# A change to a kernel

A Trainium2 kernel in raw Bass. Each change is traced through the code before it is run; then its result is given, and at the end why.

## The inputs

From the reference program:

~~~python
kernel_name = 'mk_macaron_d1_jaxref_r8_43d6f5'
~~~

The reference program's inputs, by name, type and shape:

~~~text
L0_attn_x: float32 [4, 1024, 256]
L0_attn_w_q: float32 [256, 256]
L0_attn_w_k: float32 [256, 256]
L0_attn_w_v: float32 [256, 256]
L0_attn_w_o: float32 [256, 256]
L0_attn_gate: float32 [1]
L0_attn_memories: float32 [4, 256, 256]
L0_attn_memory_norms: float32 [4, 256]
L0_ffn_w_gate: float32 [1024, 256]
L0_ffn_w_up: float32 [1024, 256]
L0_ffn_w_down: float32 [256, 1024]
~~~

## The kernel

This version passes the check below. Parts that the changes do not touch are left out, as marked.

~~~python
from contextlib import ExitStack
import concourse.bass as bass
from concourse import mybir
F32 = mybir.dt.float32
F32R = mybir.dt.float32r
BF16 = mybir.dt.bfloat16
ALU = mybir.AluOpType
ACT = mybir.ActivationFunctionType
AX = mybir.AxisListType
P = 128
B, S, D, F = 4, 1024, 256, 1024
HEADS, HD, MEM = 16, 16, 4
TOK = B * S
TILES = TOK // P
CT = 4
# ... lines 16 to 18 left out
FK = F // P
# ... lines 20 to 22 left out
BT = S // P
# ... lines 24 to 32 left out
class Tally:
    def __init__(self, sem, credit=0, step=1):
        self.sem, self.credit, self.step = sem, credit, step
    def after(self, i):
        return (i + (self.credit + 1)) * self.step
    def give(self, eng):
        if self.credit:
            eng.sem_inc(self.sem, self.credit * self.step)
# ... lines 41 to 52 left out
UNITS = [(qt, h, k0, min(k0 + CW, (qt + 1) * P))
         for qt in range(BT) for h in range(GH) for k0 in range(0, (qt + 1) * P, CW)]
# ... lines 55 to 60 left out
def timeline(next1, next2):
# ... lines 62 to 76 left out
    while walk2 or units < len(walk1):
# ... lines 78 to 89 left out
        if units < len(walk1) and not early and (not walk2 or ring[-RING] <= t or ready > ring[-RING]):
# ... lines 91 to 95 left out
            out.append(("scores1", ahead, u))
# ... lines 97 to 128 left out
RING_STEPS = ("scores1", "maxrows", "outT")
def numbered(groups, n):
    out = []
    for steps in groups:
        out.append([])
        for step, *a in steps:
# ... lines 135 to 139 left out
    return numbered([timeline(not last or g + 1 < GROUPS, not last or g + 2 < GROUPS) for g in range(GROUPS)], 0)
def count(turn_list):
    return sum(n is not None for steps in turn_list for _, _, n in steps)
PER_BATCH = count(turns(False))
# ... lines 144 to 149 stand in the diff
def ring_before(n):
    return next(k for k in range(n - 1, n - 2 * RING, -1) if ring_bank(k) == ring_bank(n))
def build(nc, x, wg, wu, wd, wq, wk, wv, wo, memT, norms, gate, out):
    ctx = ExitStack()
    with ctx:
# ... lines 155 to 166 left out
        v_dram = nc.dram_tensor("v_groups", [B, GROUPS, P, BT, GH * VW], F32, kind="Internal").ap()
        o_dram = nc.dram_tensor("o_groups", [B, GROUPS, P, BT, GH * HD], F32, kind="Internal").ap()
        X = sb("X", [P, TILES, D])
        wgs, wus = pair("wg", [P, DK, F]), pair("wu", [P, DK, F])
        wds = pair("wd", [P, FK, D])
# ... lines 172 to 187 left out
        with ExitStack() as att:
# ... lines 189 to 192 left out
            with ExitStack() as r:
                gT = pair("gT", [P, FK, CW], r)
                silu = sb("silu", [P, 2, CW], F32, r)
                gated = sb("gated", [P, 2, CW], F32, r)
                with ExitStack() as r2:
                    wqkvo_raw = sb("wqkvo_raw", [P, 4, DK, D], F32, r2)
                    memT_raw = sb("memT_raw", [P, MEM, DK, D], F32, r2)
                    wd_raw = sb("wd_raw", [P, FK, D], F32, r2)
# ... lines 201 to 207 left out
            with ExitStack() as r:
# ... lines 209 to 217 left out
                rawc = sb("rawc", [P, BT, MEM], F32, r)
                rinv = sb("rinv", [P, BT, MEM], F32, r)
# ... lines 220 to 225 left out
                coef = sb("coef", [P, BT, MEM], F32, r)
        with ExitStack() as r:
            Q, K, Vg = ([None] * GROUPS for _ in range(3))
            def slot(g):
                Q[g] = sb(f"Q{g}", [P, 2, GH, CW], BF16, r)
                K[g] = sb(f"K{g}", [P, GH, S], BF16, r)
                Vg[g] = sb(f"Vg{g}", [P, BT, GH * VW], F32, r)
# ... lines 233 to 236 left out
            Lg = sb("Lg", [P, 2, BT, GH * HD], F32, r)
# ... lines 238 to 246 left out
        x0_in, x1_in, xr_in = sem("x0_in"), sem("x1_in"), sem("xr_in")
# ... lines 248 to 251 left out
        wd_hi, wd_lo = sem("wd_hi"), sem("wd_lo")
# ... lines 253 to 275 left out
        ffn1, ffn2 = Ffn("1"), Ffn("2")
# ... lines 277 to 281 left out
        ph_done, rest_done = Tally(sem("ph_done")), Tally(sem("rest_done"), 4)
        pm_done, pl_done = Tally(sem("pm_done")), Tally(sem("pl_done"), 4)
        part_out = [Tally(sem(f"part_out{o}"), 1, 48) for o in range(2 * DK)]
        min_done, qe_done = Tally(sem("min_done")), Tally(sem("qe_done"))
        sf_done, sh_done, sl_done = Tally(sem("sf_done"), 2), Tally(sem("sh_done")), Tally(sem("sl_done"), 2)
        v_ready, v_free = Tally(sem("v_ready")), Tally(sem("v_free"))
        va_out = [Tally(sem(f"va_out{t}"), 1, 16) for t in range(CT)]
# ... lines 289 to 291 left out
        am_ready, am_done = Tally(sem("am_ready")), Tally(sem("am_done"), 2)
# ... lines 293 to 302 left out
        mrow_in = [Tally(sem(f"mrow_in{i}"), 1, 16 * 3) for i in range(2)]
        o_out, oT_ready = Tally(sem("o_out"), 1), Tally(sem("oT_ready"), 2)
        rden_done = Tally(sem("rden_done"))
        L_out = [Tally(sem(f"L_out{r}"), 1, 16) for r in range(2)]
        def apart(eng):
            eng.nop(nofuse=True)
        def dve_stats(dve, n, chunk):
            if not first(n):
                dve.wait_ge(mv_done, n * CT)
                dve.wait_ge(ve_done, n)
                apart(dve)
            for t in range(CT):
                dve.bn_stats(stats[:, t, :], X[:, chunk * CT + t, :]).then_inc(st_done, 1)
            for t in range(CT):
                dve.wait_ge(st_done, n * CT + (t + 1))
                apart(dve)
                dve.bn_aggr(mv[:, t, :], stats[:, t, :]).then_inc(mv_done, 1)
# ... lines 320 to 329 left out
        def dve_norm(dve, n, chunk):
            dve.wait_ge(rs_done, n + 1)
            if not first(n):
                dve.wait_ge(xTr_done, n * DK)
            for t in range(CT):
                dve.tensor_scalar(xn[:, t, :], X[:, chunk * CT + t, :], mv[:, t, 0:1], rstd[:, t:t + 1],
                                  ALU.subtract, ALU.mult).then_inc(xn_done, 1)
# ... lines 337 to 348 left out
        def dve_xT(dve, n):
            for k in range(DK):
                dve.wait_ge(xh_done, n * DK + (k + 1))
                dve.tensor_tensor(xT[1][:, k, :], bank[k][:, :], xT[0][:, k, :].bitcast(F32),
                                  ALU.subtract).then_inc(xl_done, 1)
# ... lines 354 to 360 left out
        def pe_ffn_up(pe, f, c, more, before=None):
            for j in range(FK):
                if before is not None:
                    before(j)
                i = c * FK + j
# ... lines 366 to 372 left out
        def pe_ffn_down(pe, f, c, t):
# ... lines 374 to 376 left out
            for j in range(FK):
                if t == 0:
                    pe.wait_ge(f.lo_done.sem, f.lo_done.after(c * FK + j))
                for n, (a, b) in enumerate(((0, 0), (0, 1), (1, 0))):
                    last = pe.matmul(dst, gT[a][:, j, t * P:(t + 1) * P], wds[b][:, j, :],
                                     start=j == 0 and n == 0, stop=j == FK - 1 and n == 2)
# ... lines 383 to 398 left out
        def pe_ffn(pe, f, c, n_next, between=None, before=None):
            pe_ffn_up(pe, f, c, n_next is not None, before)
            if before is not None:
                before(FK)
            if between is not None:
                between()
            if f.second and n_next is not None:
                pe_proj(pe, f, c + 1)
            for t in range(CT):
                if n_next is not None and t == (CT - 1 if f.second else 0):
                    pe_xT(pe, n_next)
                pe_ffn_down(pe, f, c, t)
        def act_ffn(act, f, c, n_next, between=None):
            def hi(j):
                i = c * FK + j
# ... lines 414 to 417 left out
            for j in range(FK):
                i = c * FK + j
# ... lines 420 to 424 left out
                if f.second and n_next is not None and j == 4:
                    act_proj(act, f, c + 1)
                if between is not None:
                    between(j)
            hi(FK - 1)
            if n_next is not None:
                act_xT(act, n_next)
# ... lines 432 to 435 left out
        def dve_proj_lo(dve, f, c):
            for k in range(DK):
                dve.wait_ge(f.oh.sem, f.oh.after(c * DK + k))
                dve.tensor_tensor(oT[1][:, k, :], bank[k][:, :], oT[0][:, k, :].bitcast(F32),
                                  ALU.subtract).then_inc(f.ol.sem, 1)
# ... lines 441 to 445 left out
        def dve_ffn(dve, f, c, n_next, next_chunk, between=None):
            for j in range(FK):
                i = c * FK + j
# ... lines 449 to 453 left out
                if n_next is not None and not f.second:
                    if j == 2:
                        if f is ffn1:
# ... lines 457 to 459 left out
                        dve_stats(dve, n_next, next_chunk)
                    if j == 5:
                        dve_norm(dve, n_next, next_chunk)
                if n_next is not None and f.second and j == 4:
                    dve_proj_lo(dve, f, c + 1)
                if between is not None:
                    between(j)
            if n_next is not None and f.second:
                dve_residual(dve, f, next_chunk, f.proj_at(c + 1), 1.0)
                dve.wait_ge(f.x_done.sem, f.x_done.after(f.proj_at(c + 1) + (CT - 1)))
                dve_stats(dve, n_next, next_chunk)
                dve_down(dve, f, c, (0, 1))
                dve_norm(dve, n_next, next_chunk)
                dve_down(dve, f, c, (2,))
                dve_xT(dve, n_next)
                dve_down(dve, f, c, (3,))
            elif n_next is not None:
                dve_xT(dve, n_next)
                if between is not None:
                    between(FK)
                dve_down(dve, f, c, range(CT))
            else:
                dve_down(dve, f, c, range(CT))
        def dve_down(dve, f, c, ts):
            for t in ts:
                i = f.down_at(c) + t
# ... lines 486 to 492 stand in the diff
                pool.tensor_tensor(gT[1][:, j, :], gated[:, j % 2, :], gT[0][:, j, :].bitcast(F32),
# ... lines 494 to 501 stand in the diff
        def v_bank(t):
            return bank[t // 2][:, (t % 2) * D:(t % 2 + 1) * D]
        ring_at = [bank[0], bank[1], bank[3]]
        def ring_done(b, n):
            return ring_free.after(b * PER_BATCH + (n + len(START)))
        block = ctx.enter_context(nc.Block())
        @block.sync
        def _(sp):
            x_v = x.rearrange("(n p) d -> p n d", p=P)
            out_v = out.rearrange("(n p) d -> p n d", p=P)
            sp.dma_start(X[:, 0:CT, :], x_v[:, 0:CT, :]).then_inc(x0_in, 16)
            for i in range(UP):
                cols = slice(i * UW, (i + 1) * UW)
                sp.dma_start(wg_raw[:, :, cols], wg[:, :, cols]).then_inc(up_in["wg"][i], 16)
                sp.dma_start(wu_raw[:, :, cols], wu[:, :, cols]).then_inc(up_in["wu"][i], 16)
            sp.dma_start(X[:, CT:2 * CT, :], x_v[:, CT:2 * CT, :]).then_inc(x1_in, 16)
            sp.dma_start(wd_raw[:, :, :], wd).then_inc(w_in["wd"], 16)
            for c in range(2, CHUNKS):
                sp.dma_start(X[:, c * CT:(c + 1) * CT, :], x_v[:, c * CT:(c + 1) * CT, :]).then_inc(xr_in, 16)
            sp.dma_start(nrm_raw[:, :, :], norms).then_inc(w_in["small"], 16)
            sp.dma_start(gate_sb[:, :], gate.partition_broadcast(P)).then_inc(w_in["small"], 16)
            for i, w in enumerate((wq, wk, wv, wo)):
                sp.dma_start(wqkvo_raw[:, i, :, :], w).then_inc(w_in["wqkvo"], 16)
            sp.dma_start(memT_raw[:, :, :, :], memT).then_inc(w_in["memT"], 16)
            for t in part_out + va_out:
                t.give(sp)
            def project_chunk(b, cc):
                k = b * 2 + cc
                for o in range(2 * DK):
                    dst = q_parts if o < DK else k_parts
                    for s, done in enumerate((ph_done, pm_done, pl_done)):
                        sp.wait_ge(done.sem, done.after(k * 4 + o))
                        sp.dma_start(dst[s, (o % DK) * P:(o % DK + 1) * P, bass.ds(b * S + cc * CW, CW)],
                                     part[s][:, o, :]).then_inc(part_out[o].sem, 16)
                for t in range(CT):
                    sp.wait_ge(v_free.sem, v_free.after(k * CT + t))
# ... lines 538 to 552 stand in the diff
                    v = parts[s, g * GH * HD:(g + 1) * GH * HD, bass.ds(b * S + t0, n)]
                    return v.rearrange("(h d) t -> d h t", h=GH)
                for i in range(6):
                    rows = slice(i * HD, (i + 1) * HD)
                    for qc in range(2):
# ... lines 558 to 563 stand in the diff
                    sp.wait_ge(done.sem, done.after(2 * G + i))
                    dst = Q[g][PARTS + s:PARTS + s + 1, i, :, :].rearrange("o h (t q) -> o (h t) q", q=P)
                    sp.dma_start(dst, mx_part[s][:, i, :]).then_inc(mrow_in[i].sem, 16)
            def core_turn(b, last=False):
                plan = turns(last)
                for g in range(GROUPS):
                    G = b * GROUPS + g
                    if not (last and g > 0):
                        if not first(G):
                            sp.wait_ge(pv_done.sem, pv_done.after(G * NQ - 1))
                        load(*after_groups(b, g, 3))
                    if not (last and g == GROUPS - 1):
                        max_rows(*after_groups(b, g, 1), 0)
                        max_rows(*after_groups(b, g, 1), 1)
# ... lines 578 to 584 stand in the diff
            max_rows(0, 0, 0)
            max_rows(0, 0, 1)
            with sp.Fori(0, B - 1) as b:
                core_turn(b)
            core_turn(B - 1, True)
            for t in L_out:
                sp.wait_ge(t.sem, t.after(2 * B - 1))
            def load_o(b, cc):
                for g in range(GROUPS):
                    sp.dma_start(o_in[:, :, g, :], o_dram[b, g, :, cc * CT:(cc + 1) * CT, :]).then_inc(ffn2.o_in.sem, 16)
            load_o(0, 0)
            sp.wait_ge(ffn2.oTr.sem, ffn2.oTr.after(DK - 1))
            load_o(0, 1)
            def ffn2_pair(b, last=False):
                for cc in range(2):
                    c = b * 2 + cc
                    if not last:
                        sp.wait_ge(ffn2.oTr.sem, ffn2.oTr.after((c + 1) * DK + (DK - 1)))
                        load_o(b + 1, cc)
                    sp.wait_ge(ffn2.x_done.sem, ffn2.x_done.after(ffn2.down_at(c) + (CT - 1)))
                    sp.dma_start(out_v[:, bass.ds(c * CT, CT), :],
                                 X[:, bass.ds(c * CT, CT), :]).then_inc(ffn2.stored, 16)
            with sp.Fori(0, B - 1) as b:
                ffn2_pair(b)
            ffn2_pair(B - 1, True)
            sp.wait_ge(ffn2.stored, 16 * CHUNKS)
        @block.gpsimd
        def _(pool):
# ... lines 613 to 618 left out
                               pattern=[[-1, P]], channel_multiplier=1).then_inc(consts, 1)
            tri = mask[:, S - P:S]
            pool.affine_select(out=tri, in_=tri, compare_op=ALU.is_ge, fill=MASKED, base=0,
                               pattern=[[-1, P]], channel_multiplier=1).then_inc(consts, 1)
            pool.wait_ge(consts, 4)
# ... lines 624 to 637 stand in the diff
            pool.wait_ge(ffn1.d_ready.sem, ffn1.d_ready.after(CHUNKS * CT - 1))
            pool.wait_ge(mwo_ready.sem, mwo_ready.after(DK * MEM - 1))
            pool.memset(va[:, :, :, HD:VW], 1.0).then_inc(va_ones, 1)
            pl_done.give(pool)
            sl_done.give(pool)
            def project_chunk(b, cc):
                k = b * 2 + cc
                if not first(k):
                    pool_rstd(pool, k + CHUNKS)
                def sig_lo(o):
                    pool.wait_ge(sh_done.sem, sh_done.after(k * DK + o))
                    pool.tensor_tensor(sig[1][:, o, cc * CW:(cc + 1) * CW], elu[:, o, :],
                                       sig[0][:, o, cc * CW:(cc + 1) * CW].bitcast(F32),
                                       ALU.subtract).then_inc(sl_done.sem, 1)
                for o in range(DK):
                    sig_lo(o)
                for o in range(2 * DK):
                    pool.wait_ge(pm_done.sem, pm_done.after(k * 4 + o))
                    pool.wait_ge(part_out[o].sem, part_out[o].after(k - 1))
                    apart(pool)
                    pool.tensor_tensor(part[2][:, o, :], rest[:, o, :], part[1][:, o, :],
                                       ALU.subtract).then_inc(pl_done.sem, 1)
            project_chunk(0, 0)
            project_chunk(0, 1)
            with pool.Fori(0, B - 1) as pb:
                project_chunk(pb + 1, 0)
                project_chunk(pb + 1, 1)
            pool.wait_ge(am_done.sem, am_done.after(2 * B * BT - 1))
            for t in part_out + va_out:
                pool.wait_ge(t.sem, t.after(2 * B - 1))
            for g in range(GROUPS):
                pool.memset(K[g][PARTS:ROWS, :, :], 1.0).then_inc(k_ones, 1)
            def core_maxrows(b, g, i, done):
                m = 2 * (b * GROUPS + g) + i
                pool.wait_ge(ring_free.sem, done)
                pool.wait_ge(mrow_in[i].sem, mrow_in[i].after(b * GROUPS + (g - 1)))
                apart(pool)
                pool.tensor_copy(mx_part[1][:, i, :], mx_rest[:, i, :]).then_inc(mm_done.sem, 1)
                pool.wait_ge(mm_done.sem, mm_done.after(m))
                pool.tensor_tensor(mx_part[2][:, i, :], mx_rest[:, i, :], mx_part[1][:, i, :],
                                   ALU.subtract).then_inc(ml_done.sem, 1)
# ... lines 679 to 685 left out
            def core_turn(b, last=False):
                plan = turns(last)
                for g in range(GROUPS):
                    G = b * GROUPS + g
                    for step, a, n in plan[g]:
                        if step == "scores2" and a[1]:
                            causal(G, a[0])
                        elif step == "maxrows":
                            core_maxrows(*after_groups(b, g, a[0]), a[1], ring_done(b, n))
            for step, a, n in START:
                if step == "maxrows":
                    core_maxrows(0, *a, ring_done(0, n))
            causal(0, 0)
            with pool.Fori(0, B - 1) as b:
                core_turn(b)
            core_turn(B - 1, True)
            pool_rstd(pool, 2 * CHUNKS)
            with pool.Fori(0, CHUNKS - 1) as c:
                pool_ffn(pool, ffn2, c, c + (2 * CHUNKS + 1))
            pool_ffn(pool, ffn2, CHUNKS - 1, None)
        @block.scalar
        def _(act):
            for t in (ffn1.silu_done, ffn2.silu_done):
                t.give(act)
            act.preload_act_table(ACT.Silu)
            def up_part(i):
                cols = slice(i * UW, (i + 1) * UW)
                for n, dst, src in (("wg", wgs, wg_raw), ("wu", wus, wu_raw)):
                    act.wait_ge(up_in[n][i], 16)
                    act.activation(dst[0][:, :, cols], src[:, :, cols], ACT.Copy).then_inc(up_hi, 1)
            def ffn_weights(j):
                if j < UP - 1:
                    up_part(j + 1)
                if j == 4:
                    act.wait_ge(w_in["wd"], 16)
# ... lines 721 to 728 stand in the diff
            def attention_weights(j):
                if j == 0:
                    act.wait_ge(w_in["wqkvo"], 64)
                if j < 4:
# ... lines 733 to 739 left out
            act_ffn(act, ffn1, CHUNKS - 1, CHUNKS, attention_weights)
# ... lines 741 to 746 left out
            def project_chunk(b, cc):
                k = b * 2 + cc
                if not first(k):
                    act_xT(act, k + CHUNKS)
                def high(o):
                    act.wait_ge(qk_ready.sem, qk_ready.after(k * 4 + o))
                    act.wait_ge(part_out[o].sem, part_out[o].after(k - 1))
                    act.activation(part[0][:, o, :], qk_bank[o], ACT.Copy).then_inc(ph_done.sem, 1)
                def middle(o):
                    act.wait_ge(rest_done.sem, rest_done.after(k * 4 + o))
                    act.activation(part[1][:, o, :], rest[:, o, :], ACT.Copy).then_inc(pm_done.sem, 1)
                def exp(o):
                    act.wait_ge(min_done.sem, min_done.after(k * DK + o))
                    act.activation(elu[:, o, :], elu[:, o, :], ACT.Exp).then_inc(qe_done.sem, 1)
                def sig_hi(o):
                    act.wait_ge(sf_done.sem, sf_done.after(k * DK + o))
                    act.activation(sig[0][:, o, cc * CW:(cc + 1) * CW], elu[:, o, :], ACT.Copy).then_inc(sh_done.sem, 1)
                high(0)
                exp(0)
                high(1)
                exp(1)
                sig_hi(0)
                middle(0)
                high(2)
                sig_hi(1)
                middle(1)
                high(3)
                middle(2)
                middle(3)
                for t in range(CT):
                    act.wait_ge(v_ready.sem, v_ready.after(k * CT + t // 2 * 2 + 1))
                    act.wait_ge(va_out[t].sem, va_out[t].after(k - 1))
                    if first(k) and t == 0:
                        act.wait_ge(va_ones, 1)
                    act.activation(va[:, t, :, 0:HD], v_bank(t).rearrange("p (h e) -> p h e", h=HEADS),
                                   ACT.Copy).then_inc(v_free.sem, 1)
            def act_project(b):
                for cc in range(2):
                    project_chunk(b, cc)
# ... lines 786 to 790 left out
                act.activation(rexp[:, :], rel[:, :], ACT.Exp, bias=rmax[:, 0:1],
                               accum_out=rsum[:, 0:1]).then_inc(rexp_done.sem, 1)
            act_project(0)
            with act.Fori(0, B - 1) as pb:
                act_project(pb + 1)
            p_done.give(act)
            o_out.give(act)
            act.wait_ge(am_done.sem, am_done.after(2 * B * BT - 1))
            def core_maxrows(b, g, i, n):
                m = 2 * (b * GROUPS + g) + i
                act.wait_ge(mT_ready.sem, mT_ready.after(m))
                act.wait_ge(mrow_in[i].sem, mrow_in[i].after(b * GROUPS + (g - 1)))
                act.activation(mx_part[0][:, i, :], ring_at[ring_bank(n)][0:MX, 0:P], ACT.Copy, scale=-1.0).then_inc(mh_done.sem, 1)
            def exps(G, i, pair):
                w = QUADS[i % NQ][2]
# ... lines 806 to 811 left out
            def core_turn(b, last=False):
                plan = turns(last)
                for g in range(GROUPS):
                    G = b * GROUPS + g
                    for step, a, n in plan[g]:
                        if step == "scores2":
                            exps(G, *a)
                        elif step == "maxrows":
                            core_maxrows(*after_groups(b, g, a[0]), a[1], n)
                        elif step == "pv" and a[0] in LAST_QUAD:
                            qc = LAST_QUAD.index(a[0])
                            act.wait_ge(pv_done.sem, pv_done.after(G * NQ + a[0]))
                            act.wait_ge(oT_ready.sem, oT_ready.after(2 * G + qc - 2))
                            act.activation(Osb[:, qc, :], bank[2][:, :], ACT.Copy).then_inc(o_out.sem, 1)
            for step, a, n in START:
                if step == "maxrows":
                    core_maxrows(0, *a, n)
            exps(0, 0, 0)
            exps(0, 0, 1)
            with act.Fori(0, B - 1) as b:
                core_turn(b)
            core_turn(B - 1, True)
            act.preload_act_table(ACT.Silu)
            act_proj(act, ffn2, 0)
            act_xT(act, 2 * CHUNKS)
            with act.Fori(0, CHUNKS - 1) as c:
                act_ffn(act, ffn2, c, c + (2 * CHUNKS + 1))
            act_ffn(act, ffn2, CHUNKS - 1, None)
        @block.vector
        def _(dve):
# ... lines 842 to 850 stand in the diff
                    dve.wait_ge(up_hi, 2 * i + n + 1)
                    dve.tensor_tensor(w[1][:, :, cols], raw[:, :, cols], w[0][:, :, cols].bitcast(F32),
                                      ALU.subtract).then_inc(up_lo, 1)
# ... lines 854 to 861 stand in the diff
            def attention_weights(j):
                if 1 <= j <= 4:
                    w = (wqs, wks, wvs, wos)[j - 1]
                    dve.wait_ge(sp_hi, j)
                    dve.tensor_tensor(w[1][:, :, :], wqkvo_raw[:, j - 1, :, :], w[0][:, :, :].bitcast(F32),
                                      ALU.subtract).then_inc(sp_lo, 1)
                if j == 6:
                    dve.wait_ge(sp_hi, 6)
                    dve.tensor_tensor(nrm[1][:, :, :], nrm_raw[:, :, :], nrm[0][:, :, :].bitcast(F32),
                                      ALU.subtract).then_inc(sp_lo, 1)
                    dve.tensor_tensor(memTs[1][:, :, :, :], memT_raw[:, :, :, :], memTs[0][:, :, :, :].bitcast(F32),
                                      ALU.subtract).then_inc(sp_lo, 1)
                if j == FK:
                    for i in range(DK * MEM):
                        dve.wait_ge(mwo_hi, i + 1)
                        at = (slice(None), i // MEM, slice((i % MEM) * D, (i % MEM + 1) * D))
                        dve.tensor_tensor(mwo[1][at], half(i % 2)[:, 0:D], mwo[0][at].bitcast(F32),
                                          ALU.subtract).then_inc(mwo_lo.sem, 1)
            mwo_lo.give(dve)
            dve_ffn(dve, ffn1, CHUNKS - 1, CHUNKS, 0, attention_weights)
# ... lines 882 to 888 left out
            for t in (rest_done, sf_done, am_done):
                t.give(dve)
            def project_chunk(b, cc):
                k = b * 2 + cc
                def low(o):
                    dve.wait_ge(ph_done.sem, ph_done.after(k * 4 + o))
                    dve.wait_ge(pl_done.sem, pl_done.after(k * 4 + (o - 4)))
                    dve.tensor_tensor(rest[:, o, :], qk_bank[o], part[0][:, o, :],
                                      ALU.subtract).then_inc(rest_done.sem, 1)
                def q_min(o):
                    dve.wait_ge(ph_done.sem, ph_done.after(k * 4 + o))
                    dve.wait_ge(sl_done.sem, sl_done.after(k * DK + (o - DK)))
                    apart(dve)
                    dve.tensor_scalar(elu[:, o, :], qk_bank[o], 0.0, None, ALU.min).then_inc(min_done.sem, 1)
                def q_elu(o):
                    dve.wait_ge(qe_done.sem, qe_done.after(k * DK + o))
                    dve.scalar_tensor_tensor(elu[:, o, :], qk_bank[o], 0.0, elu[:, o, :], ALU.max,
                                             ALU.add).then_inc(sf_done.sem, 1)
                q_min(0)
                low(0)
                q_min(1)
                q_elu(0)
                low(1)
                q_elu(1)
                low(2)
                low(3)
            def memory_weights(b):
# ... lines 916 to 922 left out
                dve.tensor_scalar(rawc[:, :, :], half(2)[:, 0:BT * MEM].rearrange("p (t m) -> p t m", m=MEM),
# ... lines 924 to 936 left out
                dve.tensor_tensor(coef[:, :, :], rinv[:, :, :], wmem[:, :].unsqueeze(1).broadcast_to([P, BT, MEM]),
                                  ALU.mult).then_inc(raw_step, 1)
                dve.wait_ge(raw_step, b * RAW + 8)
            def memory_add(b, t):
                for m in range(MEM):
                    if m % 2 == 0:
                        dve.wait_ge(am_ready.sem, am_ready.after((b * BT + t) * 2 + m // 2))
                    tile = X[:, b * BT + t, :]
                    last = dve.scalar_tensor_tensor(tile, half(2 + m // 2)[:, m % 2 * D:(m % 2 + 1) * D],
                                                    coef[:, t, m:m + 1], tile, ALU.mult, ALU.add)
                    if m % 2:
                        last.then_inc(am_done.sem, 1)
                        if m < MEM - 1:
                            dve.wait_ge(am_done.sem, am_done.after((b * BT + t) * 2))
                    else:
                        last.then_inc(am_step, 1)
                        dve.wait_ge(am_step, (b * BT + t) * 2 + (m // 2 + 1))
            project_chunk(0, 0)
            dve_stats(dve, CHUNKS + 1, 1)
            dve_norm(dve, CHUNKS + 1, 1)
            dve_xT(dve, CHUNKS + 1)
            project_chunk(0, 1)
            memory_weights(0)
            with dve.Fori(0, B - 1) as pb:
                for cc in range(2):
                    k = pb * 2 + (2 + cc)
                    dve_stats(dve, k + CHUNKS, k)
                    memory_add(pb, cc * CT)
                    dve_norm(dve, k + CHUNKS, k)
                    memory_add(pb, cc * CT + 1)
                    memory_add(pb, cc * CT + 2)
                    dve_xT(dve, k + CHUNKS)
# ... lines 969 to 977 stand in the diff
                s = ring_at[ring_bank(n)][:, 0:k1 - k0]
                col = (qt // CT + k0 // CW) * MX + h * CT + qt % CT
                dve.wait_ge(s_ready.sem, s_ready.after(G * NU + u))
                if u == 0 and not first(G) and not first(G - 1):
                    dve.wait_ge(mT_ready.sem, mT_ready.after(2 * G - 3))
                apart(dve)
                dve.tensor_tensor_reduce(out=s, in0=s, in1=mask[:, S - qt * P - P + k0:S - qt * P - P + k1], scale=1.0,
                                         scalar=-3.0e38, op0=ALU.add, op1=ALU.max,
                                         accum_out=rmx[:, g % 2, col:col + 1]).then_inc(ring_free.sem, 1)
                if u == NU - 1:
                    dve.wait_ge(ring_free.sem, done)
                    h1 = rmx[:, g % 2, MX:2 * MX]
                    dve.tensor_tensor(h1, h1, rmx[:, g % 2, 2 * MX:3 * MX], ALU.max).then_inc(mx_both.sem, 1)
            def core_maxrows(b, g, i, n):
                m = 2 * (b * GROUPS + g) + i
                dve.wait_ge(mh_done.sem, mh_done.after(m))
                dve.wait_ge(mrow_in[i].sem, mrow_in[i].after(b * GROUPS + (g - 1)))
                dve.scalar_tensor_tensor(mx_rest[:, i, :], ring_at[ring_bank(n)][0:MX, 0:P], -1.0, mx_part[0][:, i, :],
                                         ALU.mult, ALU.subtract).then_inc(ring_free.sem, 1)
            def heads_out(b, g, qc, n):
# ... lines 998 to 1003 left out
                if qc == 0:
                    dve.wait_ge(L_out[g % 2].sem, L_out[g % 2].after(b * 2 + (g // 2 - 1)))
# ... lines 1006 to 1009 left out
            def core_turn(b, last=False):
                plan = turns(last)
                for g in range(GROUPS):
                    for step, a, n in plan[g]:
                        if step == "scores1":
                            row_max(*after_groups(b, g, a[0]), a[1], n, ring_done(b, n))
                        elif step == "maxrows":
# ... lines 1017 to 1027 stand in the diff
            dve_proj_lo(dve, ffn2, 0)
            dve_residual(dve, ffn2, 0, 0, 1.0)
            dve.wait_ge(ffn2.x_done.sem, ffn2.x_done.after(CT - 1))
            dve_stats(dve, 2 * CHUNKS, 0)
            dve_norm(dve, 2 * CHUNKS, 0)
            dve_xT(dve, 2 * CHUNKS)
            with dve.Fori(0, CHUNKS - 1) as c:
# ... lines 1035 to 1037 left out
        def _(pe):
            pe.wait_ge(consts, 4)
            for f in (ffn1, ffn2):
                f.d_ready.give(pe)
            pe_xT(pe, 0)
            pe.wait_ge(xl_done, DK)
            def ffn_weights(j):
                if j == FK:
                    pe.wait_ge(wd_lo, 2)
                elif j % (FK // UP) == 0:
                    pe.wait_ge(up_lo, 2 * (j // (FK // UP)) + 2)
            pe_ffn(pe, ffn1, 0, 1, before=ffn_weights)
            with pe.Fori(1, CHUNKS - 1) as c:
                pe.wait_ge(xl_done, c * DK + DK)
                pe_ffn(pe, ffn1, c, c + 1)
            pe.wait_ge(xl_done, CHUNKS * DK)
            def memories_wo():
                pe.wait_ge(ffn1.silu_done.sem, ffn1.silu_done.after(CHUNKS * FK - 1))
# ... lines 1056 to 1062 left out
            pe_ffn(pe, ffn1, CHUNKS - 1, None, memories_wo)
            pe.wait_ge(ffn1.x_done.sem, ffn1.x_done.after(CHUNKS * CT - 1))
            pe.wait_ge(ffn1.mul_done.sem, ffn1.mul_done.after(CHUNKS * FK - 1))
            pe.wait_ge(mwo_lo.sem, mwo_lo.after(DK * MEM - 1))
            def project_chunk(b, cc):
                k = b * 2 + cc
                pe.wait_ge(xl_done, (k + CHUNKS) * DK + DK)
                for o in range(2 * DK):
                    w = wqs if o < DK else wks
                    if o < DK:
                        pe.wait_ge(sf_done.sem, sf_done.after(k * DK + (o - DK)))
                    pe.wait_ge(rest_done.sem, rest_done.after(k * 4 + (o - 4)))
                    products(pe, qk_bank[o], w, xT, lambda a, kk: a[:, kk, (o % DK) * P:(o % DK + 1) * P],
                             lambda a, kk: a[:, kk, :], DK).then_inc(qk_ready.sem, 1)
                for t in range(CT):
                    products(pe, v_bank(t), xT, wvs, lambda a, kk: a[:, kk, t * P:(t + 1) * P],
                             lambda a, kk: a[:, kk, :], DK).then_inc(v_ready.sem, 1)
            def norms_of(b):
                pe.wait_ge(am_done.sem, am_done.after(b * 2 * BT - 1))
# ... lines 1082 to 1087 left out
                for t in range(BT):
# ... lines 1089 to 1094 left out
            def memory_tile(b, t):
                for hf in range(2):
                    if t == 0:
                        pe.wait_ge(raw_step, b * RAW + (3, 5)[hf])
                    pe.wait_ge(am_done.sem, am_done.after((b * BT + t) * 2 + (hf - 2)))
                    products(pe, half(2 + hf), sig, mwo, lambda a, k: a[:, k, t * P:(t + 1) * P],
                             lambda a, k: a[:, k, hf * CW:(hf + 1) * CW], DK).then_inc(am_ready.sem, 1)
            def project_xT(k):
                pe.wait_ge(v_free.sem, v_free.after(k * CT - 1))
                pe_xT(pe, k + CHUNKS)
            project_chunk(0, 0)
            project_xT(1)
            project_chunk(0, 1)
            norms_of(0)
            with pe.Fori(0, B - 1) as pb:
                for cc in range(2):
                    for t in range(CT - 1):
                        memory_tile(pb, cc * CT + t)
                    project_xT(pb * 2 + (2 + cc))
# ... lines 1114 to 1122 stand in the diff
            def next_bank(b, n):
                if ring_before(n) >= -len(START):
                    pe.wait_ge(ring_free.sem, ring_done(b, ring_before(n)))
                return ring_at[ring_bank(n)]
            def scores1(b, g, u, s):
                qt, h, k0, k1 = UNITS[u]
                if u == 0:
                    pe.wait_ge(stack_in[g].sem, stack_in[g].after(b))
                pe.matmul(s[:, 0:k1 - k0], Q[g][0:PARTS, qt // CT, h, qt % CT * P:(qt % CT + 1) * P],
                          K[g][0:PARTS, h, k0:k1], start=True, stop=True).then_inc(s_ready.sem, 1)
            def scores2(b, g, i, pair):
# ... lines 1134 to 1137 left out
                if i % NQ in FIRST_QUAD and pair == 0:
                    pe.wait_ge(mrow_in[qc].sem, mrow_in[qc].after(G))
# ... lines 1140 to 1158 left out
            def core_maxrows(b, g, i, s):
                if i:
                    pe.wait_ge(mx_both.sem, mx_both.after(b * GROUPS + g))
                pe.transpose(s[0:MX, 0:P], rmx[:, g % 2, i * MX:(i + 1) * MX], ident[:, :]).then_inc(mT_ready.sem, 1)
# ... lines 1163 to 1167 left out
            def core_turn(b, last=False):
                plan = turns(last)
                for g in range(GROUPS):
                    for step, a, n in plan[g]:
                        if step == "scores1":
                            s = next_bank(b, n)
                            scores1(*after_groups(b, g, a[0]), a[1], s)
# ... lines 1175 to 1177 left out
                            pv(b, g, a[0])
                        elif step == "maxrows":
                            s = next_bank(b, n)
                            core_maxrows(*after_groups(b, g, a[0]), a[1], s)
# ... lines 1182 to 1193 stand in the diff
            with pe.Fori(0, B - 1) as b:
                core_turn(b)
            core_turn(B - 1, True)
            pe.wait_ge(ring_free.sem, ring_done(B - 1, count(turns(True)) - 1))
# ... lines 1198 to 1200 left out
            with pe.Fori(0, CHUNKS - 1) as c:
# ... lines 1202 to 1206 left out
def kernel(L0_attn_x, L0_attn_w_q, L0_attn_w_k, L0_attn_w_v, L0_attn_w_o, L0_attn_gate, L0_attn_memories,
# ... lines 1208 to 1234 left out
    return r.results[0]["out_0"].reshape(B, S, D)
~~~

## The check

Each version is built for the chip and then run in the instruction-level simulator with its race detector on. The run must end, and the outputs must be finite and agree with the reference within bounds. A version can fail by a data race, a semaphore race, a deadlock, NaN or inf, wrong values, a read of memory that it has not written, or a refusal by the build. The simulator fills memory that was never written with NaN and refuses most reads of bytes that still belong to an earlier tile. The race detector takes semaphore waits and drains, with what follows from them, as order. Queue order serves between TensorE's matmuls and transposes, except in the row-tile case below; on another engine it does not order a compute instruction's write after an earlier compute instruction's read, whatever the distance. It also counts as data races, when nothing orders them, two engines on one PSUM bank and 32-partition quadrant, reads included; two matmuls from different row tiles of one tiling mode into one bank and quadrant; and two Pool instructions in which different Q7 cores both read or both write the same 16 partitions, the cores being counted from each operand's start partition. A wait on an engine's compute instruction covers its earlier compute instructions. Most reads of SBUF or PSUM bytes last written under another tensor's name are refused, padding included.

## Change 1, to the kernel above

~~~diff
--- before.py
+++ after.py
@@ -144,6 +144,7 @@
 _START = ([("scores1", 0, u) for u in range(NU0 + RING)] + [("maxrows", 0, 0)]
           + [("scores1", 0, u) for u in range(NU0 + RING, NU)] + [("scores1", 1, u) for u in range(RING)]
           + [("maxrows", 0, 1)] + [("scores1", 1, u) for u in range(RING, NU0)])
+EARLY = 3
 START = numbered([_START], -len(_START))[0]
 def ring_bank(n):
     return (n if n >= 0 else n + PER_BATCH) % RING
@@ -486,7 +487,7 @@
                 dve.wait_ge(f.d_ready.sem, f.d_ready.after(i))
                 dve.scalar_tensor_tensor(X[:, c * CT + t, :], bank[2 + t % 2][:, 0:D], 0.5,
                                          X[:, c * CT + t, :], ALU.mult, ALU.add).then_inc(f.x_done.sem, 1)
-        def pool_ffn(pool, f, c, n_next, between=None):
+        def pool_ffn(pool, f, c, n_next):
             for j in range(FK):
                 i = c * FK + j
                 pool.wait_ge(f.hi_done.sem, f.hi_done.after(i))
@@ -494,8 +495,6 @@
                                    ALU.subtract).then_inc(f.lo_done.sem, 1)
                 if j == 3 and n_next is not None and not f.second:
                     pool_rstd(pool, n_next)
-                if between is not None:
-                    between(j)
             if n_next is not None and f.second:
                 pool_rstd(pool, n_next)
         qk_bank = [half(0), half(1), bank[2][:, :], bank[3][:, :]]
@@ -538,15 +537,6 @@
                     sp.dma_start(v_dram[b, :, :, cc * CT + t, :].rearrange("g p e -> p g e"),
                                  va[:, t, :, :].rearrange("p (g h) e -> p g (h e)", g=GROUPS)
                                  ).then_inc(va_out[t].sem, 16)
-            with sp.Fori(0, B) as b:
-                for cc in range(2):
-                    project_chunk(b, cc)
-            for t in part_out + va_out:
-                sp.wait_ge(t.sem, t.after(2 * B - 1))
-            mrow_in[0].give(sp)
-            mrow_in[1].give(sp)
-            for t in L_out:
-                t.give(sp)
             def load(b, g):
                 done = stack_in[g].sem
                 def rows_of(parts, s, t0, n):
@@ -558,6 +548,20 @@
                         sp.dma_start(Q[g][rows, qc, :, :], rows_of(q_parts, Q_ROWS[i], qc * CW, CW)).then_inc(done, 16)
                     sp.dma_start(K[g][rows, :, :], rows_of(k_parts, K_ROWS[i], 0, S)).then_inc(done, 16)
                 sp.dma_start(Vg[g][:, :, :], v_dram[b, g, :, :, :]).then_inc(done, 16)
+            with sp.Fori(0, B - 1) as b:
+                for cc in range(2):
+                    project_chunk(b, cc)
+            for t in part_out + va_out:
+                sp.wait_ge(t.sem, t.after(2 * (B - 1) - 1))
+            load(0, 0)
+            for cc in range(2):
+                project_chunk(B - 1, cc)
+            for t in part_out + va_out:
+                sp.wait_ge(t.sem, t.after(2 * B - 1))
+            mrow_in[0].give(sp)
+            mrow_in[1].give(sp)
+            for t in L_out:
+                t.give(sp)
             def max_rows(b, g, i):
                 G = b * GROUPS + g
                 for s, done in enumerate((mh_done, mm_done, ml_done)):
@@ -578,7 +582,6 @@
                     outs = [n for step, a, n in plan[g] if step == "outT"]
                     sp.wait_ge(ring_free.sem, ring_done(b, outs[-1]))
                     sp.dma_start(o_dram[b, g, :, :, :], Lg[:, g % 2, :, :]).then_inc(L_out[g % 2].sem, 16)
-            load(0, 0)
             sp.wait_ge(am_done.sem, am_done.after(2 * B * BT - 1))
             load(0, 1)
             load(0, 2)
@@ -624,14 +627,7 @@
             pool_rstd(pool, 0)
             for t in (ffn1.lo_done, ffn2.lo_done):
                 t.give(pool)
-            def down_weights(j):
-                if j == 5:
-                    for i in range(2):
-                        rows = slice(i * FK // 2, (i + 1) * FK // 2)
-                        pool.wait_ge(wd_hi, i + 1)
-                        pool.tensor_tensor(wds[1][:, rows, :], wd_raw[:, rows, :], wds[0][:, rows, :].bitcast(F32),
-                                           ALU.subtract).then_inc(wd_lo, 1)
-            pool_ffn(pool, ffn1, 0, 1, down_weights)
+            pool_ffn(pool, ffn1, 0, 1)
             with pool.Fori(1, CHUNKS - 1) as c:
                 pool_ffn(pool, ffn1, c, c + 1)
             pool_ffn(pool, ffn1, CHUNKS - 1, CHUNKS)
@@ -721,8 +717,8 @@
                     for i in range(2):
                         rows = slice(i * FK // 2, (i + 1) * FK // 2)
                         act.activation(wds[0][:, rows, :], wd_raw[:, rows, :], ACT.Copy).then_inc(wd_hi, 1)
+            up_part(0)
             act_xT(act, 0)
-            up_part(0)
             act_ffn(act, ffn1, 0, 1, ffn_weights)
             with act.Fori(1, CHUNKS - 1) as c:
                 act_ffn(act, ffn1, c, c + 1)
@@ -842,9 +838,6 @@
             for f in (ffn1, ffn2):
                 f.mul_done.give(dve)
                 f.x_done.give(dve)
-            dve.wait_ge(x0_in, 16)
-            dve_stats(dve, 0, 0)
-            dve_norm(dve, 0, 0)
             def up_part(i):
                 cols = slice(i * UW, (i + 1) * UW)
                 for n, (w, raw) in enumerate(((wgs, wg_raw), (wus, wu_raw))):
@@ -854,8 +847,17 @@
             def ffn_weights(j):
                 if j < UP - 1:
                     up_part(j + 1)
+                if j == 6:
+                    for i in range(2):
+                        rows = slice(i * FK // 2, (i + 1) * FK // 2)
+                        dve.wait_ge(wd_hi, i + 1)
+                        dve.tensor_tensor(wds[1][:, rows, :], wd_raw[:, rows, :], wds[0][:, rows, :].bitcast(F32),
+                                          ALU.subtract).then_inc(wd_lo, 1)
+            dve.wait_ge(x0_in, 16)
+            dve_stats(dve, 0, 0)
+            dve_norm(dve, 0, 0)
+            up_part(0)
             dve_xT(dve, 0)
-            up_part(0)
             dve_ffn(dve, ffn1, 0, 1, 1, ffn_weights)
             with dve.Fori(1, CHUNKS - 1) as c:
                 dve_ffn(dve, ffn1, c, c + 1, c + 1)
@@ -969,9 +971,6 @@
                     memory_add(pb, cc * CT + 3)
                     project_chunk(pb + 1, cc)
                 memory_weights(pb + 1)
-            for t in range(BT):
-                memory_add(B - 1, t)
-            dve.wait_ge(am_done.sem, am_done.after(2 * B * BT - 1))
             def row_max(b, g, u, n, done):
                 G = b * GROUPS + g
                 qt, h, k0, k1 = UNITS[u]
@@ -1017,11 +1016,16 @@
                             core_maxrows(*after_groups(b, g, a[0]), a[1], n)
                         elif step == "outT":
                             heads_out(b, g, a[0], n)
-            for step, a, n in START:
-                if step == "scores1":
-                    row_max(0, *a, n, ring_done(0, n))
-                else:
-                    core_maxrows(0, *a, n)
+            def start(steps):
+                for step, a, n in steps:
+                    if step == "scores1":
+                        row_max(0, *a, n, ring_done(0, n))
+                    else:
+                        core_maxrows(0, *a, n)
+            for t in range(BT):
+                memory_add(B - 1, t)
+                start(START[t * EARLY:(t + 1) * EARLY])
+            start(START[BT * EARLY:])
             with dve.Fori(0, B - 1) as b:
                 core_turn(b)
             core_turn(B - 1, True)
@@ -1114,9 +1118,6 @@
                     memory_tile(pb, cc * CT + CT - 1)
                     project_chunk(pb + 1, cc)
                 norms_of(pb + 1)
-            for t in range(BT):
-                memory_tile(B - 1, t)
-            pe.wait_ge(am_done.sem, am_done.after(2 * B * BT - 1))
             pv_done.give(pe)
             mT_ready.give(pe)
             oT_ready.give(pe)
@@ -1182,12 +1183,20 @@
                         elif step == "outT":
                             s = next_bank(b, n)
                             core_outT(b, g, a[0], s)
-            for step, a, n in START:
-                s = next_bank(0, n)
-                if step == "scores1":
-                    scores1(0, *a, s)
-                else:
-                    core_maxrows(0, *a, s)
+            def start(steps):
+                for step, a, n in steps:
+                    s = next_bank(0, n)
+                    if step == "scores1":
+                        scores1(0, *a, s)
+                    else:
+                        core_maxrows(0, *a, s)
+            pe.wait_ge(v_free.sem, v_free.after(2 * B * CT - 1))
+            pe.wait_ge(rest_done.sem, rest_done.after(8 * B - 1))
+            for t in range(BT):
+                memory_tile(B - 1, t)
+                start(START[t * EARLY:(t + 1) * EARLY])
+            pe.wait_ge(am_done.sem, am_done.after(2 * B * BT - 1))
+            start(START[BT * EARLY:])
             pe.wait_ge(k_ones, GROUPS)
             scores2(0, 0, 0, 0)
             scores2(0, 0, 0, 1)
~~~

### Trace

1. The diff, hunk by hunk.
   - `EARLY = 3` is a new constant used to slice `START`.
   - `pool_ffn` loses `between`; no buffer changes.
   - SP: the projection loop now covers B-1 batches. Then `load(0, 0)` fills `Q[0]`, `K[0]`, `Vg[0]`, and the last batch and the `give` calls follow. The later `load(0, 0)` goes away.
   - Pool: `down_weights` (`wds[1]`, `wd_raw`, `wd_hi`, `wd_lo`) is removed.
   - ACT: `up_part(0)` moves ahead of `act_xT(act, 0)`.
   - DVE: `up_part(0)` moves ahead of `dve_xT(dve, 0)`. The `wds[1]` subtraction arrives at `j == 6`.
   - DVE: the last `memory_add(B - 1, t)` loop and its `am_done` wait move down, interleaved with three `START` steps per tile.
   - PE: the last `memory_tile(B - 1, t)` loop moves down and is interleaved the same way, with new waits on `v_free` and `rest_done` before it. The `am_done` wait now comes after tile 7.

2. The removed `between`. The only call that passed it, `pool_ffn(pool, ffn1, 0, 1, down_weights)`, is changed too, and the other printed calls use at most `n_next`. This closes.

3. The down-weight split on DVE. ACT writes `wds[0]` in `ffn_weights(4)` and increments `wd_hi` once per half. DVE waits `wd_hi` at 1 and then 2 and increments `wd_lo` to 2. PE waits `wd_lo` 2 in `before(FK)`, after all its up matmuls. Could DVE at j = 6 starve ACT at j = 4? ACT at that point needs `up_hi` work of its own, `w_in["wd"]`, PE's up results and DVE's `mul_done` up to j = 3, which DVE raises before its j = 6 work. PE's `before(j)` needs `up_lo`, which DVE issues in `up_part(j + 1)` for j < UP - 1, and that order is unchanged. The operands are SBUF tensors, legal on DVE. No cycle shows in the printed lines.

4. `up_part(0)` first on ACT and DVE. ACT waits `up_in[n][0]`, which SP raises without waiting on compute. DVE waits `up_hi` at 1 and 2, which ACT now raises before `act_xT`. PE's `pe_xT(pe, 0)` needs `dve_norm`, which still precedes `up_part(0)` on DVE. Nothing in `up_part(0)` needs PE, so there is no loop.

5. SP's early load. For b = 0..2 the chunks are k = 0..5. `part_out` has credit 1 and step 48, so `after(2 * (B - 1) - 1)` is `after(5)` = 7 × 48 = 336: 48 of credit plus six chunks of 48. SP has issued no more at that point, so 336 means all six have landed. `va_out` gives 7 × 16 = 112 in the same way. The DRAM rows of batch 0 are therefore complete before `load(0, 0)` reads them.

6. Does the SBUF destination of that load lie over bytes the last batch still uses? `Q[0]`, `K[0]` and `Vg[0]` are allocated in a stack opened after `with ExitStack() as att`. What they overlay is partly left out. The load used to stand after all eight chunks had been sent. This stays open as a possibility and is not a finding.

7. PSUM banks of the interleave. `memory_tile` writes `half(2)` and `half(3)`; the ring is `bank[0]`, `bank[1]`, `bank[3]`. The last users of the ring banks are `v_bank` (banks 0 and 1) and `qk_bank[3]`. PE waits `v_free.after(2 * B * CT - 1)` = after(31), the last of 32 V copies. It also waits `rest_done.after(8 * B - 1)` = after(31), which is k = 7, o = 3, the last `low`. ACT's `high(3)` precedes that `low` through `ph_done`. The ring banks are free, so this closes.

8. Which `START` steps now run among the memory tiles? `turns` and NU0 are left out in part, so the sizes are derived. `L_out[g % 2].after(b * 2 + (g // 2 - 1))`, with the final `after(2 * B - 1)`, means two groups per parity per batch, so GROUPS = 4 and GH = 4. `ring_at` has three entries indexed by `% RING`, so RING = 3.
   - CW = 512: a batch of S = 1024 is two chunks `cc`, each of CT × P = 512 tokens.
   - `UNITS` for qt = 0..3 has one unit per head: 16. For qt = 4..7 it has two: 32. So NU = 48.
   - `maxrows` with i = 0 transposes `rmx` columns 0 to MX, which are filled by units with qt < 4, numbers 0 to 15. NU0 = 16 fits that.
   - `next_bank` makes that transpose wait on the row maximum three ring steps back, unit NU0. This covers units 0 to 15, which agrees.

9. Slices with EARLY = 3. `START` index 0 to 18 is `scores1` of group 0, units 0 to 18. Index 19 is `("maxrows", 0, 0)`, and index 20 onward is `scores1` again.
   - t = 0 runs 0, 1, 2; t = 3 runs 9, 10, 11; t = 5 runs 15, 16, 17.
   - t = 6 runs 18, 19, 20, so `maxrows(0, 0)` falls here; t = 7 runs 21, 22, 23.
   - On DVE the order is `memory_add(3, 6)`, `row_max` of unit 18, `core_maxrows(0, 0, 0, n)`, `row_max` of unit 20, `memory_add(3, 7)`.

10. Who answers `core_maxrows` on DVE? It begins `dve.wait_ge(mh_done.sem, mh_done.after(m))` with m = 0. The producer is ACT's `act.activation(mx_part[0][:, i, :], ...).then_inc(mh_done.sem, 1)`. Even if `mh_done` carried a credit, `after(0)` counts the credit plus one, so a real ACT increment is needed. Where does ACT issue it? In its own `START` loop, which stands after
   `act.wait_ge(am_done.sem, am_done.after(2 * B * BT - 1))`.
   No hunk touches that wait.

11. What completes that wait? `am_done` has credit 2 (given by DVE) and two increments per tile. `after(63)` = 63 + 3 = 66 = 2 + 64, so all 32 tiles are needed, `memory_add(3, 7)` included. Before that tile DVE has raised only 2 + 62 = 64. DVE is held at `mh_done` ahead of `memory_add(3, 7)`, and its queue is strict FIFO according to the Trainium skill. ACT waits for `am_done` 66; DVE waits for `mh_done`, which only ACT raises. Can PE break it? PE may transpose and issue `memory_tile(3, 7)`, but the adding is DVE's. Pool and SP sit at the same `am_done` value. The cycle is closed on every schedule.

12. Would a different NU0 escape? The step must fall at index 21 or later to run after `memory_add(3, 7)`, so NU0 would have to be at least 18. The half-row layout in step 8 gives 16.

13. Remaining places. PE's `scores1` waits `stack_in[0]`, now raised early, so units 0 to 18 can run. `rmx` is now written before the last memory tiles finish; its placement is left out, so an overlap with `sig`, `mwo` or `coef` is possible but cannot be shown.

14. Ranking. The certain fault is the wait cycle at t = 6 between DVE (`mh_done`) and ACT (`am_done`). The overlay questions of steps 6 and 13 would be met earlier in time, but rest on unseen lines. The forecast is a run that stops with DVE, ACT, Pool and SP waiting for ever.

Verdict before the run: it deadlocks (chance of passing: 4 in 100).

### Result

The version deadlocked.

~~~text
DeadlockException: Deadlock detected!
simulate(): machine quiescent with 9 timeline(s) still parked — deadlock:
  Core 0: DVE waits for ACT, ACT waits for DVE.
  The program has branches, so an instruction said to be still to come may never run.
  Core 0: DVE is stuck at I-4736 (EventSemaphore, just before kernel.py:994): mh_done (Sem200) is 0 and must be >= 1. ACT I-2412 (Activation, kernel.py:799) would add 1, but comes 1 instruction after I-2411, where ACT is stuck; 15 more instructions would add to it.
  Core 0: ACT is stuck at I-2411 (EventSemaphore, just before kernel.py:799): am_done (Sem185) is 64 and must be >= 66. DVE I-4744 (TensorScalarPtr, kernel.py:947) would add 1, but comes 6 instructions after I-4736, where DVE is stuck; 1 more instruction would add to it.
  Core 0: PL is stuck at I-1246 (EventSemaphore, just after kernel.py:654): am_done (Sem185) is 64 and must be >= 66. DVE I-4744 (TensorScalarPtr, kernel.py:947) would add 1, but comes 6 instructions after I-4736, where DVE is stuck; 1 more instruction would add to it.
  Core 0: SP is stuck at I-379 (DMACopy, kernel.py:548): am_done (Sem185) is 64 and must be >= 66. DVE I-4744 (TensorScalarPtr, kernel.py:947) would add 1, but comes 6 instructions after I-4736, where DVE is stuck; 1 more instruction would add to it.
  Core 0: PE is stuck at I-8347 (Matmult, kernel.py:1132): ring_free (Sem193) is 19 and must be >= 20. DVE I-4737 (TensorScalarPtr, kernel.py:994) would add 1, but comes 1 instruction after I-4736, where DVE is stuck; 396 mor
~~~

## Trying a fix

Steps 9 to 11 found this: DVE holds at `mh_done` 0 of 1, ACT at `am_done` 64 of 66. `EARLY = 3` set it off. `BT * EARLY` must not exceed index 19 of `("maxrows", 0, 0)`, so 2 is the largest value; DVE and PE both slice by it.

~~~diff
--- before.py
+++ after.py
@@ -145,5 +145,5 @@
           + [("scores1", 0, u) for u in range(NU0 + RING, NU)] + [("scores1", 1, u) for u in range(RING)]
           + [("maxrows", 0, 1)] + [("scores1", 1, u) for u in range(RING, NU0)])
-EARLY = 3
+EARLY = 2
 START = numbered([_START], -len(_START))[0]
 def ring_bank(n):
~~~

With 2, the eight slices hold only `scores1` units 0 to 15, which need neither ACT nor Pool. DVE then reaches `memory_add(3, 7)`, `am_done` reaches 66, and ACT can answer the `maxrows` step. Both engines keep the same step order. The risk is a race that the deadlock hid: the early `load(0, 0)` or `rmx` may overlay bytes whose placement is left out. The first run passed those accesses, which weighs against it. Chance of passing: 80 in 100.

The patched version passed the check.

The patched version passes the check, so the cycle is cured; it was not run on a chip. The patch keeps the interleave but gives up eight of the 24 early `START` steps. "`BT * EARLY` must not exceed index 19" is too strict: the slice of t = 7 already follows `memory_add(3, 7)`, so `(BT - 1) * EARLY` is what counts; 2 is still the largest value. Moving ACT's `am_done` wait below its `START` loop would break this cycle too, but ACT would then write `mx_part[0]` before the last memory tiles are finished, and the placement of `mx_part` is left out. No run tested the early load or the down-weight split alone.

## Why change 1 failed

An engine must not wait for another's answer while that answer stands behind a wait for work which the first engine has queued later. The code decides the case, with the Trainium skill's strict FIFO for VectorE and ScalarE. In the kernel before the change DVE finished every `memory_add` before `START`, so ACT's wait was harmless. The same waits would hang a chip.

The trace in hindsight. Steps 9 to 11 decided it: steps 10 and 11 hold, and so does the place that step 9 gives to `maxrows(0, 0)`. Two side remarks are false, and neither touches the verdict. Step 1 says that DVE's `am_done` wait moves down, but the diff removes it from DVE and adds none there. Step 9 names `row_max` of unit 20 after the `maxrows`, but index 20 is unit 19, since index 19 is the `maxrows`. PE's stop fits step 11's remark that it may issue `memory_tile(3, 7)`: a need for 20 points to index 22, in the slice of t = 7.

Step 8 rested on sizes derived from partly left-out lines; the `ring_free` numbers agree with NU0 = 16. The overlay doubts of steps 6 and 13 rested on unseen allocations. The patched version keeps the early load and the interleave, with shorter slices, and passes, so the check finds no fault there in it; that settles nothing about a chip. Step 7 closed without the left-out definition of `half`, and the patched version passes with the same banks.

To carry over. When work on one engine is interleaved with steps that need another engine's answer, check that the answering engine is not still behind a wait that needs work queued after the blocked step, and count which increments come after that step.
